# A change to a kernel

A Trainium2 kernel in raw Bass. Each change is traced through the code before it is run; then its result is given, and at the end why.

## The inputs

From the reference program:

~~~python
kernel_name = 'mk_gnn_preln_d4_gnn_r32_a25cd8'
~~~

The reference program's inputs, by name, type and shape:

~~~text
x: float32 [3125, 128]
src: int32 [100000]
dst: int32 [100000]
edge_attr_50: float32 [100000, 50]
edge_type_8: int32 [100000]
edge_weight: float32 [100000]
L0_gnn_W1l: float32 [128, 256]
L0_gnn_b1: float32 [256]
L0_gnn_W1r: float32 [128, 256]
L0_gnn_gamma: float32 [256]
L0_gnn_beta: float32 [256]
L0_gnn_W2l: float32 [256, 128]
L0_gnn_b2: float32 [128]
L0_gnn_W2r: float32 [256, 128]
L1_gnn_mlp_w1: float32 [50, 128]
L1_gnn_mlp_b1: float32 [128]
L1_gnn_mlp_w2: float32 [128, 128]
L1_gnn_mlp_b2: float32 [128]
L1_gnn_lin1_w: float32 [128, 128]
L1_gnn_lin2_w: float32 [128, 128]
L1_gnn_lin2_b: float32 [128]
L1_gnn_lin_w: float32 [128, 128]
L1_gnn_lin_b: float32 [128]
L2_gnn_w1: float32 [8, 128, 128]
L2_gnn_sl1: float32 [128, 128]
L2_gnn_b1: float32 [128]
L2_gnn_w2: float32 [8, 128, 128]
L2_gnn_sl2: float32 [128, 128]
L2_gnn_b2: float32 [128]
L3_gnn_kernel: float32 [128, 128]
L3_gnn_bias: float32 [128]
L3_gnn_skip_weight: float32 [128]
~~~

## The kernel

This version passes the check below. Parts that the changes do not touch are left out, as marked.

~~~python
import concourse.bass as bass
from concourse import mybir
from contextlib import ExitStack
import numpy as np
fp32 = mybir.dt.float32
bf16 = mybir.dt.bfloat16
i32 = mybir.dt.int32
ALU = mybir.AluOpType
ACT = mybir.ActivationFunctionType
AX = mybir.AxisListType
N_NODES = 3125
N_EDGES = 100000
D = 128
H2 = 2
N_GAUSS = 50
N_REL = 8
P = 128
N_TILES = -(-N_NODES // P)
NODES = N_TILES * P
# ... lines 20 to 29 left out
WIN = 64
A_GROUPS = 76
A_TURNS = A_GROUPS // SLOTS
A_WIN = 20
# ... lines 34 to 42 left out
AGG = NODES + WIN
BANK = 512
COLS = [(c, min(BANK, NODES - c)) for c in range(0, NODES, BANK)]
QUADS = [(t, min(4, N_TILES - t)) for t in range(0, N_TILES, 4)]
# ... lines 47 to 50 left out
SELU_SCALE = 1.0507009873554805
SELU_ALPHA = 1.6732632423543772
# ... lines 53 to 58 left out
        self.sem, self.value = sem, 0
    def at(self, n):
        return self.value + n
    def passed(self, n):
        self.value += n
def build_gnn(nc, a, out):
    with ExitStack() as ctx:
        def sb(name, shape, dt=fp32):
            return ctx.enter_context(nc.sbuf_tensor(name, shape, dt))
# ... lines 68 to 77 left out
        h_cols = sb("h_cols", [P, H2, NODES])
        m_cols = sb("m_cols", [P, NODES])
        agg = sb("agg", [P, 2, AGG])
# ... lines 81 to 118 left out
        ident = sb("ident", [P, P])
        ones = sb("ones", [P, P])
        eps_t = sb("eps_t", [P, 1])
        w1lr = sb("w1lr", [P, 2, H2 * D])
# ... lines 123 to 136 left out
        stats = sb("stats", [P, N_TILES, 6])
        mean_var = sb("mean_var", [P, N_TILES, 2])
        ln_std = sb("ln_std", [P, N_TILES])
        inv_count = sb("inv_count", [P, N_TILES])
# ... lines 141 to 159 left out
        ps = [ctx.enter_context(nc.psum_tensor(f"ps{i}", [P, BANK], fp32)) for i in range(8)]
# ... lines 161 to 163 left out
        chain_v = tally("chain_v")
# ... lines 165 to 168 left out
        taken_s = tally("taken_s")
        rows_done = tally("rows_done")
        stored = tally("stored")
        stage_out = [tally(f"stage_out{i}") for i in range(3)]
        prepared = tally("prepared")
        wanted = tally("wanted")
        input_v = tally("input_v")
        m_ready = tally("m_ready")
        z_made = tally("z_made")
        capped_z = tally("capped_z")
        logs_made = tally("logs_made")
        add_made = tally("add_made")
# ... lines 181 to 214 left out
        def link(ins, t, eng):
            ins.then_inc(t.sem, 1)
            t.passed(1)
            eng.wait_ge(t.sem, t.value)
        def prepare():
            with nc.Block() as block:
                @block.sync
                def _(sp):
# ... lines 223 to 228 left out
                    for dst, src in (
                        (w1lr[:, 0, :], a["L0_gnn_W1l"]), (w1lr[:, 1, :], a["L0_gnn_W1r"]),
                        (w2lr[:, :, 0:D], a["L0_gnn_W2l"].rearrange("(c p) m -> p c m", p=P)),
                        (w2lr[:, :, D:2 * D], a["L0_gnn_W2r"].rearrange("(c p) m -> p c m", p=P)),
# ... lines 233 to 242 left out
                        (row_vecs[:, L0_B2, :], a["L0_gnn_b2"][None, :].broadcast_to([P, D])),
                        (row_vecs[:, LIN_B, :], a["L1_gnn_lin_b"][None, :].broadcast_to([P, D])),
                        (row_vecs[:, MLP_B2, :], a["L1_gnn_mlp_b2"][None, :].broadcast_to([P, D])),
# ... lines 246 to 248 left out
                    for i, name in enumerate(("L0_gnn_b1", "L0_gnn_gamma", "L0_gnn_beta")):
                        for c in range(H2):
                            sp.dma_start(bn_vec[:, i, c:c + 1], a[name][c * P:(c + 1) * P, None]).then_inc(loaded.sem, 16)
                            n += 1
                    sp.wait_ge(prepared.sem, 1)
                    sp.dma_start(min_dram[0, :].rearrange("(p j) -> p j", j=2), span[:, 0, :]).then_inc(stored.sem, 16)
                    sp.dma_start(min_dram[1, :].rearrange("(p j) -> p j", j=2), span[:, 1, :]).then_inc(stored.sem, 16)
                    sp.wait_ge(stored.sem, 32)
# ... lines 257 to 261 left out
                def _(pool):
                    link(nc.gpsimd.memset(ident[:, :], 0.0), chain_g, pool)
                    link(nc.gpsimd.affine_select(out=ident[:, :], in_=ident[:, :], compare_op=ALU.not_equal, fill=1.0,
# ... lines 265 to 275 left out
                def _(dve):
                    dve.wait_ge(dst_in.sem, 16)
                    link(nc.vector.tensor_copy(dst_groups, dst_groups_i), chain_v, dve)
                    link(nc.vector.tensor_scalar(dst_lift, dst_groups, 0.0, float(NODES), ALU.is_lt, ALU.mult), chain_v, dve)
                    link(nc.vector.tensor_tensor(dst_lift, dst_lift, dst_groups, ALU.add), chain_v, dve)
                    link(nc.vector.tensor_reduce(span[:, 0, :], dst_lift, AX.X, ALU.min), chain_v, dve)
                    nc.vector.tensor_reduce(span[:, 1, :], dst_groups, AX.X, ALU.max).then_inc(prepared.sem, 1)
# ... lines 283 to 287 left out
                    for first, to, n in ((0, 0, A_MADE), (A_GROUPS, A_MADE, B_MADE)):
                        edges = slice(first * GROUP, (first + n) * GROUP)
                        into = slice(to * GROUP, (to + n) * GROUP)
# ... lines 291 to 293 left out
                        link(nc.vector.tensor_copy(a_src_part[:, into], temp_i), chain_v, dve)
                        link(nc.vector.tensor_scalar(temp_i, src_idx[:, edges], P.bit_length() - 1, None, ALU.arith_shift_right), chain_v, dve)
                        link(nc.vector.tensor_copy(a_src_tile[:, into], temp_i), chain_v, dve)
# ... lines 297 to 308 left out
                    nc.vector.tensor_reduce(span_max[:, 0:1], span_row, AX.X, ALU.max)
                    ab = A_GROUPS + B_GROUPS
                    nc.vector.tensor_reduce(span_max[:, 1:2], span_row[:, 0:A_GROUPS], AX.X, ALU.max)
                    nc.vector.tensor_reduce(span_max[:, 2:3], base_row[:, 0:A_GROUPS], AX.X, ALU.max)
                    nc.vector.tensor_reduce(span_max[:, 3:4], span_row[:, A_GROUPS:ab], AX.X, ALU.max)
                    nc.vector.tensor_reduce(span_max[:, 4:5], base_row[:, A_GROUPS:ab], AX.X, ALU.max)
                    link(nc.vector.tensor_reduce(span_max[:, 5:6], base_row[:, A_GROUPS:ab], AX.X, ALU.min), chain_v, dve)
# ... lines 316 to 319 left out
                    for k, (bound, is_so) in enumerate(((float(WIN), ALU.is_lt), (float(A_WIN), ALU.is_lt), (last_a, ALU.is_le),
# ... lines 321 to 323 left out
                    for k in range(1, 6):
                        link(nc.vector.tensor_tensor(fits[:, k:k + 1], fits[:, k:k + 1], fits[:, k - 1:k], ALU.mult), chain_v, dve)
                    for first, to, n, fit in ((0, 0, A_GROUPS, 2), (A_GROUPS, A_MADE, B_GROUPS, 5)):
                        temp = a_temp[:, 0:n * GROUP]
                        link(nc.vector.tensor_scalar(temp, dst_rel[:, first * GROUP:(first + n) * GROUP], 1.0, fits[:, fit:fit + 1],
                                                     ALU.add, ALU.mult), chain_v, dve)
                        link(nc.vector.tensor_scalar(a_dst_rel[:, to * GROUP:(to + n) * GROUP], temp, -1.0, None, ALU.add), chain_v, dve)
# ... lines 331 to 337 left out
                    link(nc.vector.tensor_scalar(turns_f[:, 0:1], a_fit, float(A_TURNS), None, ALU.mult), chain_v, dve)
                    link(nc.vector.scalar_tensor_tensor(turns_f[:, 2:3], b_fit, float(B_TURNS), turns_f[:, 0:1], ALU.mult, ALU.add), chain_v, dve)
                    for k, less in ((0, A_TAIL), (2, 0)):
                        link(nc.vector.tensor_scalar(turns_f[:, k + 1:k + 2], turns_f[:, k:k + 1], -1.0, float(TURNS - less),
                                                     ALU.mult, ALU.add), chain_v, dve)
# ... lines 343 to 345 left out
            for t, n in ((dst_in, 16), (edges_in, 48), (prepared, 1), (wanted, 1), (stored, 32), (stage_out[0], 32)):
                t.passed(n)
        def node_phase(front=None, residual=None, norm=True, weight=None, layer=None, h_table=False, to_out=False,
                       clear=False, clear_first=False, clear_adjacency=False):
            n_quads = len(QUADS)
            lag = 2 if not norm else 5 if layer is not None else 3
            steps = n_quads + lag + 1
            stage = h_rows[:, :, :].rearrange("p t f -> p (t f)")
            rel_stage = m_cols[:, :]
            if layer is not None and residual is not None:
                rel_stage = h_cols[:, 1, :]
            half = N_REL * D // 2
            ADD, TURNED, PROD = (ps[1], ps[2]), ps[3], ps[4:8]
            full_tiles = N_NODES // P
            def quad(q):
                t, n = QUADS[q]
                return t, n, slice(t * P, (t + n) * P)
            def in_range(q):
                return 0 <= q < n_quads
            with nc.Block() as block:
                @block.tensor
                def _(pe):
                    def tail(q):
                        t, n, _ = quad(q)
                        pe.wait_ge(cols_ready.sem, cols_ready.at(q + 1))
                        if weight is not None:
                            if q >= 4:
                                pe.wait_ge(taken_s.sem, taken_s.at(q - 3))
                            for i in range(n):
                                last = nc.tensor.matmul(PROD[q % 4][:, i * P:(i + 1) * P], h_cols[:, 0, (t + i) * P:(t + i + 1) * P],
                                                        weight, start=True, stop=True)
                            last.then_inc(made_t.sem, 1)
                        if layer is not None:
                            for u in range(t, t + n):
                                if u >= 2:
                                    pe.wait_ge(taken_v.sem, taken_v.at(u - 1))
                                    pe.wait_ge(taken_s.sem, taken_s.at(u - 1))
                                for part in range(2):
                                    last = nc.tensor.matmul(PROD[2 * (u % 2) + part][:, :], h_cols[:, 0, u * P:(u + 1) * P],
                                                            rel_w[:, layer, part * half:(part + 1) * half], start=True, stop=True)
                                last.then_inc(made_t.sem, 1)
                    if front == "softplus":
                        for q in range(n_quads):
                            t, n, cols = quad(q)
                            if q >= 4:
                                pe.wait_ge(m_ready.sem, m_ready.at(q - 3))
                            nc.tensor.matmul(PROD[q % 4][:, 0:n * P], sq_w[:, LIN2, :], agg[:, 0, cols], start=True, stop=True
                                             ).then_inc(z_made.sem, 1)
                    for step in range(steps):
                        q = step
                        if residual is not None and in_range(q):
                            t, n, cols = quad(q)
                            if front != "mean":
                                pe.wait_ge(m_ready.sem, m_ready.at(q + 1))
                            if q >= 2:
                                pe.wait_ge(x_ready.sem, x_ready.at(q - 1))
                            for i in range(n):
                                m = (agg[:, 0, :] if front == "mean" else m_cols)[:, (t + i) * P:(t + i + 1) * P]
                                into = ADD[q % 2][:, i * P:(i + 1) * P]
                                if residual is ident:
                                    last = nc.tensor.transpose(into, m, ident[:, :])
                                else:
                                    last = nc.tensor.matmul(into, m, residual, start=True, stop=True)
                            last.then_inc(add_made.sem, 1)
                        if in_range(q - lag) and (weight is not None or layer is not None):
                            if front == "softplus" and q == lag:
                                pe.wait_ge(m_ready.sem, m_ready.at(n_quads))
                            tail(q - lag)
                        if norm and in_range(q - 2):
                            t, n, cols = quad(q - 2)
# ... lines 416 to 418 left out
                            for i in range(n):
                                last = nc.tensor.transpose(TURNED[:, i * P:(i + 1) * P], h_rows[:, t + i, :], ident[:, :])
                            last.then_inc(turned.sem, 1)
                @block.scalar
                def _(act):
                    nc.scalar.preload_act_table_set("natural_log_exp_and_others")
                    def tail(q):
                        t, n, cols = quad(q)
                        if weight is not None:
                            act.wait_ge(made_t.sem, made_t.at(q + 1))
                            nc.scalar.copy(stage[:, cols], PROD[q % 4][:, 0:n * P]).then_inc(taken_s.sem, 1)
                        if layer is not None:
                            for u in range(t, t + n):
# ... lines 432 to 434 left out
                                o = (u % 3) * N_REL * D + half
                                nc.scalar.copy(rel_stage[:, o:o + half], PROD[2 * (u % 2) + 1][:, :]).then_inc(taken_s.sem, 1)
                    def exponential(q):
                        t, n, cols = quad(q)
                        act.wait_ge(capped_z.sem, capped_z.at(q + 1))
                        nc.scalar.activation(m_cols[:, cols], m_cols[:, cols], ACT.Exp).then_inc(prepared.sem, 1)
                    if front == "softplus":
                        for q in range(n_quads):
                            t, n, cols = quad(q)
                            exponential(q)
                            act.wait_ge(prepared.sem, prepared.at(q + 1))
                            nc.scalar.activation(m_cols[:, cols], m_cols[:, cols], ACT.Ln, bias=ones[:, 0:1]).then_inc(logs_made.sem, 1)
                    for step in range(steps):
                        q = step - 1
                        if front == "selu" and in_range(step):
                            exponential(step)
                        if norm and in_range(q):
                            t, n, cols = quad(q)
# ... lines 453 to 457 left out
                        if norm and in_range(q - 1):
                            t, n, cols = quad(q - 1)
# ... lines 460 to 462 left out
                                                            scale=ln_scale[:, u:u + 1])
                            last.then_inc(rows_done.sem, 1)
                        if in_range(q + 1 - lag) and (weight is not None or layer is not None):
                            tail(q + 1 - lag)
                @block.vector
                def _(dve):
                    def tail(q):
                        t, n, cols = quad(q)
                        for u in range(t, t + n):
                            if u >= 3:
                                dve.wait_ge(stage_out[u % 3].sem, stage_out[u % 3].at(16 * (u // 3)))
                            dve.wait_ge(made_t.sem, made_t.at(u + 1))
                            o = (u % 3) * N_REL * D
                            nc.vector.tensor_copy(rel_stage[:, o:o + half], PROD[2 * (u % 2)][:, :]).then_inc(taken_v.sem, 1)
                    if front == "softplus":
                        for step in range(n_quads + 1):
                            if step < n_quads:
                                t, n, cols = quad(step)
                                dve.wait_ge(z_made.sem, z_made.at(step + 1))
                                nc.vector.tensor_scalar(m_cols[:, cols], PROD[step % 4][:, 0:n * P], vecs[:, LIN2_B:LIN2_B + 1], EXP_CAP,
                                                        ALU.add, ALU.min).then_inc(capped_z.sem, 1)
                            if step:
                                t, n, cols = quad(step - 1)
                                dve.wait_ge(logs_made.sem, logs_made.at(step))
# ... lines 487 to 493 stand in the diff
                            if front == "relu":
                                if norm:
                                    nc.vector.tensor_scalar(into, src, 0.0, None, ALU.max).then_inc(m_ready.sem, 1)
                                else:
                                    nc.vector.tensor_scalar(h_cols[:, 0, cols], src, 0.0, None, ALU.max).then_inc(cols_ready.sem, 1)
# ... lines 499 to 504 stand in the diff
                                dve.wait_ge(add_made.sem, add_made.at(q + 1))
                                xs = x_rows[:, t:t + n, :].rearrange("p t f -> p (t f)")
                                if front == "mean":
                                    for i in range(n):
                                        last = nc.vector.scalar_tensor_tensor(x_rows[:, t + i, :], ADD[q % 2][:, i * P:(i + 1) * P],
                                                                              inv_count[:, t + i:t + i + 1], x_rows[:, t + i, :],
                                                                              ALU.mult, ALU.add)
                                else:
                                    last = nc.vector.tensor_tensor(xs, xs, ADD[q % 2][:, 0:n * P], ALU.add)
                                if norm:
                                    last.then_inc(chain_v.sem, 1)
                                    dve.wait_ge(chain_v.sem, chain_v.at(2 * q + 1))
                                else:
                                    last.then_inc(x_ready.sem, 1)
                            if norm:
                                for u in range(t, t + n):
                                    last = nc.vector.bn_stats(stats[:, u, :], x_rows[:, u, :])
                                last.then_inc(chain_v.sem, 1)
                                dve.wait_ge(chain_v.sem, chain_v.at((2 if residual is not None else 1) * (q + 1)))
                                for u in range(t, t + n):
                                    last = nc.vector.bn_aggr(mean_var[:, u, :], stats[:, u, :])
                                last.then_inc(x_ready.sem, 1)
                        if norm and in_range(q - 1):
                            t, n, cols = quad(q - 1)
                            dve.wait_ge(scale_ready.sem, scale_ready.at(q))
                            nc.vector.scalar_tensor_tensor(ln_shift[:, t:t + n], mean_var[:, t:t + n, 0], -1.0, ln_scale[:, t:t + n],
                                                           ALU.mult, ALU.mult).then_inc(shift_ready.sem, 1)
                        if norm and in_range(q - 2):
# ... lines 533 to 547 stand in the diff
                def _(pool):
                    if clear_first:
                        nc.gpsimd.memset(agg[:, :, :], 0.0)
                    if clear_adjacency:
                        nc.gpsimd.memset(adj_mem[:, :], 0.0)
                    if clear:
                        pool.wait_ge(add_made.sem, add_made.at(n_quads))
                        nc.gpsimd.memset(agg[:, 0, :], 0.0)
                @block.sync
                def _(sp):
                    rows_out = table.rearrange("(t p) f -> p t f", p=P)
                    if h_table or weight is not None:
                        for q0, q1 in ((0, 3), (3, 6), (6, 7)):
                            t0, t1 = QUADS[q0][0], QUADS[q1 - 1][0] + QUADS[q1 - 1][1]
                            if h_table:
                                sp.wait_ge(rows_done.sem, rows_done.at(q1))
                            else:
                                sp.wait_ge(taken_s.sem, taken_s.at(q1))
                            sp.dma_start(rows_out[:, t0:t1, :], h_rows[:, t0:t1, :]).then_inc(stored.sem, 16)
                        sp.wait_ge(stored.sem, stored.at(48))
                    if layer is not None:
                        for t in range(N_TILES):
                            sp.wait_ge(taken_v.sem, taken_v.at(t + 1))
                            sp.wait_ge(taken_s.sem, taken_s.at(t + 1))
                            o = (t % 3) * N_REL * D
                            sp.dma_start(rel_table[t * P * N_REL:(t + 1) * P * N_REL, :].rearrange("(p r) f -> p (r f)", r=N_REL),
                                         rel_stage[:, o:o + N_REL * D]).then_inc(stage_out[t % 3].sem, 16)
                        for i in range(3):
                            sp.wait_ge(stage_out[i].sem, stage_out[i].at(16 * len(range(i, N_TILES, 3))))
                    if to_out:
                        for q in range(n_quads):
                            t, n, _ = quad(q)
                            sp.wait_ge(x_ready.sem, x_ready.at(q + 1))
                            full = min(t + n, full_tiles) - t
                            if full:
                                sp.dma_start(out[t * P:(t + full) * P, :].rearrange("(t p) f -> p t f", p=P),
                                             x_rows[:, t:t + full, :]).then_inc(stored.sem, 16)
                            else:
                                sp.dma_start(out[t * P:N_NODES, :], x_rows[0:N_NODES - t * P, t, :]).then_inc(stored.sem, 16)
                        sp.wait_ge(stored.sem, stored.at(16 * n_quads))
            def count(t, n):
                if n:
                    t.passed(n)
            count(m_ready, n_quads if front in ("softplus", "selu") or (front == "relu" and norm) else 0)
            count(z_made, n_quads if front == "softplus" else 0)
            count(capped_z, n_quads if front in ("softplus", "selu") else 0)
            count(prepared, n_quads if front in ("softplus", "selu") else 0)
            count(logs_made, {"softplus": 1, "selu": 2}.get(front, 0) * n_quads)
            count(add_made, n_quads if residual is not None else 0)
            count(x_ready, n_quads if norm or residual is not None else 0)
            count(chain_v, ((2 if residual is not None else 1) * n_quads) if norm else 0)
            for t in (chain_s, scale_ready, shift_ready, rows_done, turned):
                count(t, n_quads if norm else 0)
            count(cols_ready, n_quads if norm or layer is not None else 0)
            count(made_t, n_quads if weight is not None else N_TILES if layer is not None else 0)
            count(taken_s, n_quads if weight is not None else N_TILES if layer is not None else 0)
            count(taken_v, N_TILES if layer is not None else 0)
            count(stored, 48 if h_table or weight is not None else 16 * n_quads if to_out else 0)
            if layer is not None:
                for i in range(3):
                    stage_out[i].passed(16 * len(range(i, N_TILES, 3)))
        def sage_hidden():
            n_quads = len(QUADS)
            before = h_rows[:, :, :].rearrange("p t f -> p (t f)"), h_cols[:, 1, :]
            pieces = [(c, min(BANK, N_NODES - c)) for c in range(0, N_NODES, BANK)]
# ... lines 613 to 621 stand in the diff
                        if q >= 2:
                            pe.wait_ge(m_ready.sem, m_ready.at(q - 1))
                        nc.tensor.matmul(ps[6 + q % 2][:, 0:n * P], ones[:, :], h_cols[:, 1, t * P:(t + n) * P], start=True, stop=True
                                         ).then_inc(z_made.sem, 1)
                    inverses(0)
                    inverses(1)
                    for q, (t, n) in enumerate(QUADS):
                        cols = slice(t * P, (t + n) * P)
                        pe.wait_ge(m_ready.sem, m_ready.at(q + 1))
                        for f in range(H2):
                            k = q * H2 + f
                            if k >= 6:
                                pe.wait_ge(taken_s.sem, taken_s.at(k - 5))
                            nc.tensor.matmul(ps[k % 6][:, 0:n * P], w1lr[:, 0, f * D:(f + 1) * D], m_cols[:, cols], start=True, stop=False)
                            nc.tensor.matmul(ps[k % 6][:, 0:n * P], w1lr[:, 1, f * D:(f + 1) * D], h_cols[:, 0, cols],
                                             start=False, stop=True).then_inc(made_t.sem, 1)
                        if q + 2 < n_quads:
                            inverses(q + 2)
                    for q, (t, n) in enumerate(QUADS):
                        pe.wait_ge(cols_ready.sem, cols_ready.at(H2 * (q + 1)))
                        if q >= 4:
                            pe.wait_ge(taken_v.sem, taken_v.at(q - 3))
                        for i in range(n):
                            for f in range(H2):
                                last = nc.tensor.matmul(ps[q % 4][:, i * P:(i + 1) * P], h_cols[:, f, (t + i) * P:(t + i + 1) * P],
                                                        w2lr[:, f, 0:D], start=(f == 0), stop=(f == H2 - 1))
                        last.then_inc(turned.sem, 1)
                @block.scalar
                def _(act):
                    nc.scalar.preload_act_table_set("natural_log_exp_and_others")
                    for q, (t, n) in enumerate(QUADS):
                        for f in range(H2):
                            k = q * H2 + f
                            act.wait_ge(made_t.sem, made_t.at(k + 1))
                            nc.scalar.activation(before[f][:, t * P:(t + n) * P], ps[k % 6][:, 0:n * P], ACT.Identity,
                                                 bias=bn_vec[:, 0, f:f + 1]).then_inc(taken_s.sem, 1)
                    act.wait_ge(x_ready.sem, x_ready.at(1))
                    nc.scalar.activation(ln_std[:, 0:H2], mean_var[:, 0:H2, 1], ACT.Ln, bias=eps_t[:, :]).then_inc(chain_s.sem, 1)
                    act.wait_ge(chain_s.sem, chain_s.at(1))
                    nc.scalar.activation(ln_std[:, 0:H2], ln_std[:, 0:H2], ACT.Exp, scale=-0.5).then_inc(scale_ready.sem, 1)
                    act.wait_ge(shift_ready.sem, shift_ready.at(1))
                    for q, (t, n) in enumerate(QUADS):
                        cols = slice(t * P, (t + n) * P)
                        for f in range(H2):
                            nc.scalar.activation(h_cols[:, f, cols], before[f][:, cols], ACT.Relu, bias=ln_shift[:, f:f + 1],
                                                 scale=ln_scale[:, f:f + 1]).then_inc(cols_ready.sem, 1)
                @block.vector
                def _(dve):
                    def means(q):
                        t, n = QUADS[q]
                        cols = slice(t * P, (t + n) * P)
# ... lines 673 to 693 stand in the diff
                                                 .rearrange("p s k -> p (s k)"))
                    last.then_inc(x_ready.sem, 1)
                    dve.wait_ge(scale_ready.sem, scale_ready.at(1))
                    link(nc.vector.tensor_tensor(ln_scale[:, 0:H2], ln_std[:, 0:H2], bn_vec[:, 1, :], ALU.mult), chain_v, dve)
                    link(nc.vector.tensor_tensor(ln_shift[:, 0:H2], mean_var[:, 0:H2, 0], ln_scale[:, 0:H2], ALU.mult), chain_v, dve)
                    nc.vector.tensor_tensor(ln_shift[:, 0:H2], bn_vec[:, 2, :], ln_shift[:, 0:H2], ALU.subtract).then_inc(shift_ready.sem, 1)
                    for q, (t, n) in enumerate(QUADS):
                        cols = slice(t * P, (t + n) * P)
                        dve.wait_ge(turned.sem, turned.at(q + 1))
                        nc.vector.tensor_copy(before[0][:, cols], ps[q % 4][:, 0:n * P]).then_inc(taken_v.sem, 1)
                @block.gpsimd
                def _(pool):
                    pool.wait_ge(m_ready.sem, m_ready.at(n_quads))
                    nc.gpsimd.memset(agg[:, 0, :], 0.0)
                @block.sync
                def _(sp):
                    rows_out = table.rearrange("(t p) f -> p t f", p=P)
                    for q0, q1 in ((0, 3), (3, 6), (6, 7)):
                        t0, t1 = QUADS[q0][0], QUADS[q1 - 1][0] + QUADS[q1 - 1][1]
                        sp.wait_ge(taken_v.sem, taken_v.at(q1))
                        sp.dma_start(rows_out[:, t0:t1, :], h_rows[:, t0:t1, :]).then_inc(stored.sem, 16)
# ... lines 715 to 721 stand in the diff
            link(nc.vector.tensor_scalar(cyc_round, cyc, 12582912.0, None, ALU.add), chain_v, dve)
            link(nc.vector.tensor_scalar(cyc_round, cyc_round, 12582912.0, None, ALU.subtract), chain_v, dve)
            nc.vector.tensor_tensor(cyc, cyc, cyc_round, ALU.subtract).then_inc(input_v.sem, 1)
            dve.wait_ge(edges_in.sem, edges_in.at(16))
            link(nc.vector.tensor_scalar(rel_idx[:, :], src_idx[:, :], float(N_REL), None, ALU.mult), chain_v, dve)
            link(nc.vector.tensor_tensor(rel_idx[:, :], rel_idx[:, :], type_i, ALU.add), chain_v, dve)
            rest = e_weight[:, 0:(A_GROUPS + B_MADE) * GROUP]
            for k in range(3):
                link(nc.vector.tensor_copy(a_weight_b[:, :], rest), chain_v, dve)
                link(nc.vector.tensor_copy(a_weight[:, k, :], a_weight_b[:, :]), chain_v, dve)
                if k < 2:
                    temp = a_temp[:, 0:(A_GROUPS + B_MADE) * GROUP]
                    link(nc.vector.tensor_tensor(temp, rest, a_weight[:, k, :], ALU.subtract), chain_v, dve)
                    rest = temp
            dve.wait_ge(taken_s.sem, taken_s.at(1))
            link(nc.vector.tensor_tensor(cyc, cyc, cyc, ALU.mult), chain_v, dve)
            link(nc.vector.tensor_scalar(e_cut[:, :], cyc, -1.0, 1.0, ALU.mult, ALU.add), chain_v, dve)
            dve.wait_ge(made_t.sem, made_t.at(len(QUADS) + 1))
            link(nc.vector.scalar_tensor_tensor(row_vecs[:, MLP_B2, :], ps[7][:, 0:D], -LN2, row_vecs[:, MLP_B2, :],
                                                ALU.mult, ALU.add), chain_v, dve)
            link(nc.vector.scalar_tensor_tensor(row_vecs[:, LIN_B, :], ps[7][:, D:2 * D], -LN2, row_vecs[:, LIN_B, :],
                                                ALU.mult, ALU.add), chain_v, dve)
            rest = row_vecs[:, MLP_B2, :]
            for k in range(3):
# ... lines 746 to 750 left out
            link(nc.vector.tensor_scalar(b2_left[:, 0, :], b2_parts[:, 0, :], ident[:, 0:1], None, ALU.mult), chain_v, dve)
            for k in (1, 2):
                link(nc.vector.scalar_tensor_tensor(b2_left[:, k % 2, :], b2_parts[:, k, :], ident[:, k:k + 1],
                                                    b2_left[:, (k - 1) % 2, :], ALU.mult, ALU.add), chain_v, dve)
# ... lines 755 to 757 left out
        def aside_scalar(act):
            act.wait_ge(input_v.sem, input_v.at(1))
            nc.scalar.activation(cyc, cyc, ACT.Sin, scale=float(np.pi)).then_inc(taken_s.sem, 1)
        def aside_tensor(pe):
            pe.wait_ge(taken_v.sem, taken_v.at(len(QUADS)))
            nc.tensor.matmul(ps[7][:, 0:D], ones[:, :], sq_w[:, MLP2, :], start=True, stop=True)
            nc.tensor.matmul(ps[7][:, D:2 * D], ones[:, :], sq_w[:, LIN, :], start=True, stop=True).then_inc(made_t.sem, 1)
# ... lines 765 to 769 left out
        def edge_round(source, indices, weights=None, counts=False, filters=False, add_rows=None, start=None, residual=False,
                       by_adjacency=0, build=None, sections=((None, True, None),), save_adjacency=False, load_before=None):
            r, before = rounds[0], spared[0]
# ... lines 773 to 776 left out
            SUMS, W_BANK, Z_BANK = (ps[0], ps[1]), (ps[2], ps[3]), ps[4:8]
            ADJ, A_COUNTS, PRODUCT = (ps[2], ps[3]), (ps[4], ps[5]), (ps[4], ps[5])
# ... lines 779 to 789 left out
            def turns_of(eng):
                left = eng.value_load(turns_i[0:1, 1:2], min_val=TURNS - A_TURNS - A_TAIL, max_val=TURNS - A_TAIL) + A_TAIL
                done = left * (SLOTS * before) + (r - before) * N_GROUPS
# ... lines 793 to 815 left out
            with nc.Block() as block:
# ... lines 817 to 827 left out
                if filters:
                    @block.sync
                    def _(sp):
                        cols = a["attr_cols"]
                        for s in range(SLOTS):
                            sp.dma_start(attr[:, s, :], cols[:, s * G_EDGES:(s + 1) * G_EDGES]).then_inc(attr_in[s].sem, 16)
                        with sp.Fori(1, ATTR_TURNS) as turn:
                            for s in range(SLOTS):
                                sp.wait_ge(z_ready.sem, turn * SLOTS + (s + 1 - SLOTS))
                                sp.dma_start(attr[:, s, :], cols[:, bass.ds(turn * (SLOTS * G_EDGES) + s * G_EDGES, G_EDGES)]
# ... lines 838 to 841 left out
                def _(pe):
                    more = more_windows(pe)
                    skip, left, done = turns_of(pe)
                    if start:
                        for q, (t, n) in enumerate(QUADS):
                            if q >= 2:
                                pe.wait_ge(taken_s.sem, taken_s.at(q - 1))
                            nc.tensor.matmul(ps[6 + q % 2][:, 0:n * P], start[0], h_cols[:, 0, t * P:(t + n) * P], start=True, stop=True
                                             ).then_inc(made_t.sem, 1)
                    if residual:
                        for q, (t, n) in enumerate(QUADS):
                            if q >= 2:
                                pe.wait_ge(taken_v.sem, taken_v.at(q - 1))
                            for i in range(n):
                                for f in range(H2):
                                    last = nc.tensor.matmul(ps[6 + q % 2][:, i * P:(i + 1) * P], h_cols[:, f, (t + i) * P:(t + i + 1) * P],
                                                            w2lr[:, f, D:2 * D], start=(f == 0), stop=(f == H2 - 1))
# ... lines 859 to 863 left out
                    def second_layer(slot, filt_count):
                        pe.wait_ge(filt_ready.sem, filt_count)
                        for j in range(GROUP):
                            wj = W_BANK[slot % 2][:, j * D:(j + 1) * D]
# ... lines 868 to 870 left out
                    def sums(s, hot, hot_for_counts, into, done):
                        for j in range(GROUP):
                            last = nc.tensor.matmul(into[:, 0:WIN], rows[:, s, j, :], hot[:, j, :], start=(j == 0), stop=(j == GROUP - 1))
                        if counts:
                            for j in range(GROUP):
                                last = nc.tensor.matmul(into[:, WIN:2 * WIN], hot_for_counts[0][:, :], hot_for_counts[1][:, j, :],
# ... lines 877 to 892 left out
                    def join_pairs(turn, m):
# ... lines 894 to 896 left out
                        for j in range(GROUP):
                            pairs = pair_hot[m % 2][:, j, :, :].rearrange("p t w -> p (t w)")
                            for k in range(3 if kind else 1):
                                part = weight_hot[m][:, k, j, :] if kind else part_hot[m % 2][:, j, :]
                                last = nc.tensor.matmul(ADJ[m % 2][:, 0:N_TILES * A_WIN], part, pairs, start=(j == 0 and k == 0),
# ... lines 902 to 907 left out
                    def product(k, which):
                        if k >= 2:
                            pe.wait_ge(product_added.sem, product_added.at(k - 1))
                        for t in range(N_TILES):
                            last = nc.tensor.matmul(PRODUCT[k % 2][:, 0:half], h_rows[:, t, :], adj[:, t, which * half:(which + 1) * half],
                                                    start=(t == 0), stop=(t == N_TILES - 1))
# ... lines 914 to 969 left out
                if start:
                    @block.scalar
                    def _(act):
                        for q, (t, n) in enumerate(QUADS):
                            act.wait_ge(made_t.sem, made_t.at(q + 1))
                            nc.scalar.activation(agg[:, 0, t * P:(t + n) * P], ps[6 + q % 2][:, 0:n * P], ACT.Identity,
                                                 bias=start[1], scale=start[2]).then_inc(taken_s.sem, 1)
                        if save_adjacency:
                            act.wait_ge(adj_saved.sem, 16)
                            nc.scalar.copy(adj_mem[:, :], zero_t[:, :].broadcast_to([P, N_TILES * A_COLS])).then_inc(adj_cleared.sem, 1)
# ... lines 980 to 1005 left out
                def _(dve):
# ... lines 1007 to 1014 left out
                    if residual:
                        for q, (t, n) in enumerate(QUADS):
                            dve.wait_ge(made_t.sem, made_t.at(q + 1))
                            xs = x_rows[:, t:t + n, :].rearrange("p t f -> p (t f)")
                            nc.vector.tensor_tensor(xs, xs, ps[6 + q % 2][:, 0:n * P], ALU.add).then_inc(taken_v.sem, 1)
# ... lines 1020 to 1031 left out
                    def cap(slot, count, first=False):
# ... lines 1033 to 1035 left out
                        nc.vector.tensor_scalar(soft[:, slot % 2, :], Z_BANK[slot][:, :], vecs[:, MLP_B1:MLP_B1 + 1], EXP_CAP,
                                                ALU.add, ALU.min).then_inc(z_capped.sem, 1)
                    def softplus(slot, count):
                        dve.wait_ge(ln_ready.sem, count)
                        nc.vector.scalar_tensor_tensor(filt[:, slot, :], Z_BANK[slot][:, :], vecs[:, MLP_B1:MLP_B1 + 1],
                                                       soft[:, slot % 2, :], ALU.add, ALU.max).then_inc(filt_ready.sem, 1)
                    def weigh(turn, s):
# ... lines 1043 to 1045 left out
                        nc.vector.tensor_tensor(msg, msg, W_BANK[s % 2][:, :], ALU.mult).then_inc(weighed.sem, 1)
                    def next_one_hots(turn, at_turn, s):
                        one_hots(onehot[:, s % 2, :, :], iota_f[:, 0:WIN], dst_rel, at_turn * SLOTS + s).then_inc(onehot_ready.sem, 1)
                    def add_sums(turn, at_turn, s, putting=False):
# ... lines 1050 to 1054 left out
                        into = agg[:, 0:planes, bass.ds(column, WIN)]
                        nc.vector.tensor_tensor(into, into, sum_of(SUMS[s % 2]), ALU.add).then_inc(summed.sem, 1)
                        with dve.If(more > 0):
# ... lines 1058 to 1061 left out
                            with dve.Fori(0, more) as w:
# ... lines 1063 to 1069 left out
                                into = agg[:, 0:planes, bass.ds(column, WIN)]
                                nc.vector.tensor_tensor(into, into, sum_of(SUMS[s % 2]), ALU.add).then_inc(more_summed.sem, 1)
# ... lines 1072 to 1093 left out
                    def add_pairs(turn, m):
# ... lines 1095 to 1097 left out
                        into = adj[:, :, bass.ds(column, A_WIN)]
                        nc.vector.tensor_tensor(into, into, ADJ[m % 2][:, 0:N_TILES * A_WIN].rearrange("p (t w) -> p t w", w=A_WIN), ALU.add
                                                ).then_inc(a_added.sem, 1)
                        if counts:
                            dve.wait_ge(summed.sem, turn * SLOTS + done + (m + 3))
                            into = agg[:, 1, bass.ds(column, A_WIN)]
                            nc.vector.tensor_tensor(into, into, A_COUNTS[m % 2][:, 0:A_WIN], ALU.add).then_inc(a_added.sem, 1)
                    def add_product(k, which, first):
                        dve.wait_ge(product_made.sem, product_made.at(k + 1))
                        into = agg[:, 0, first + which * half:first + (which + 1) * half]
                        nc.vector.tensor_tensor(into, into, PRODUCT[k % 2][:, 0:half], ALU.add).then_inc(product_added.sem, 1)
# ... lines 1109 to 1122 left out
                    if start:
                        dve.wait_ge(taken_s.sem, taken_s.at(len(QUADS)))
# ... lines 1125 to 1191 left out
        node_phase(front="mean", residual=ident, weight=sq_w[:, LIN1, :], clear=True)
        edge_round(table, src_idx, weights=e_cut, filters=True, add_rows=LIN_B)
        node_phase(front="softplus", residual=sq_w[:, LIN, :], layer=0, clear_adjacency=True)
        edge_round(rel_table, rel_idx, start=(sq_w[:, SL1, :], vecs[:, R_B1:R_B1 + 1], 1.0), build=(1, 2, 0))
        node_phase(front="relu", norm=False, layer=1)
        edge_round(rel_table, rel_idx, start=(sq_w[:, SL2, :], vecs[:, R_B2:R_B2 + 1], 1.0), build=(1, 1, A_MADE),
                   save_adjacency=True, sections=((B_HEAD, False, None), (None, True, None)))
        node_phase(front="relu", residual=ident, weight=sq_w[:, KER, :])
# ... lines 1200 to 1202 left out
        node_phase(front="selu", residual=ident, norm=False, to_out=True)
# ... lines 1204 to 1235 left out
~~~

## The check

Each version is built for the chip and then run in the instruction-level simulator with its race detector on. The run must end, and the outputs must be finite and agree with the reference within bounds. A version can fail by a data race, a semaphore race, a deadlock, NaN or inf, wrong values, a read of memory that it has not written, or a refusal by the build. The simulator fills memory that was never written with NaN and refuses most reads of bytes that still belong to an earlier tile. The race detector takes semaphore waits and drains, with what follows from them, as order. Queue order serves between TensorE's matmuls and transposes, except in the row-tile case below; on another engine it does not order a compute instruction's write after an earlier compute instruction's read, whatever the distance. It also counts as data races, when nothing orders them, two engines on one PSUM bank and 32-partition quadrant, reads included; two matmuls from different row tiles of one tiling mode into one bank and quadrant; and two Pool instructions in which different Q7 cores both read or both write the same 16 partitions, the cores being counted from each operand's start partition. A wait on an engine's compute instruction covers its earlier compute instructions. Most reads of SBUF or PSUM bytes last written under another tensor's name are refused, padding included.

## Change 1, to the kernel above

~~~diff
--- before.py
+++ after.py
@@ -487,7 +487,7 @@
                                 nc.vector.scalar_tensor_tensor(m_cols[:, cols], PROD[(step - 1) % 4][:, 0:n * P], vecs[:, LIN2_B:LIN2_B + 1],
                                                                m_cols[:, cols], ALU.add, ALU.max).then_inc(m_ready.sem, 1)
                     for step in range(steps):
-                        q = step - 1
+                        q = step - (2 if front == "selu" else 1)
                         if in_range(step):
                             t, n, cols = quad(step)
                             src, into = agg[:, 0, cols], m_cols[:, cols]
@@ -499,6 +499,14 @@
                             if front == "selu":
                                 nc.vector.tensor_scalar(into, src, 0.0, None, ALU.min).then_inc(capped_z.sem, 1)
                                 nc.vector.tensor_scalar(src, src, 0.0, SELU_SCALE, ALU.max, ALU.mult).then_inc(logs_made.sem, 1)
+                        if front == "selu" and in_range(step - 1):
+                            t, n, cols = quad(step - 1)
+                            into = m_cols[:, cols]
+                            dve.wait_ge(prepared.sem, prepared.at(step))
+                            nc.vector.tensor_scalar(into, into, SELU_SCALE * SELU_ALPHA, -SELU_SCALE * SELU_ALPHA,
+                                                    ALU.mult, ALU.add).then_inc(logs_made.sem, 1)
+                            dve.wait_ge(logs_made.sem, logs_made.at(min(2 * step + 1, 2 * n_quads)))
+                            nc.vector.tensor_tensor(into, into, agg[:, 0, cols], ALU.add).then_inc(m_ready.sem, 1)
                         if in_range(q):
                             t, n, cols = quad(q)
                             if residual is not None:
@@ -533,15 +541,6 @@
                             t, n, cols = quad(q - 2)
                             dve.wait_ge(turned.sem, turned.at(q - 1))
                             nc.vector.tensor_copy(h_cols[:, 0, cols], TURNED[:, 0:n * P]).then_inc(cols_ready.sem, 1)
-                        if in_range(step):
-                            t, n, cols = quad(step)
-                            into = m_cols[:, cols]
-                            if front == "selu":
-                                dve.wait_ge(prepared.sem, prepared.at(step + 1))
-                                nc.vector.tensor_scalar(into, into, SELU_SCALE * SELU_ALPHA, -SELU_SCALE * SELU_ALPHA,
-                                                        ALU.mult, ALU.add).then_inc(logs_made.sem, 1)
-                                dve.wait_ge(logs_made.sem, logs_made.at(2 * (step + 1)))
-                                nc.vector.tensor_tensor(into, into, agg[:, 0, cols], ALU.add).then_inc(m_ready.sem, 1)
                         if layer is not None and in_range(q + 1 - lag):
                             tail(q + 1 - lag)
                 @block.gpsimd
@@ -613,9 +612,6 @@
             with nc.Block() as block:
                 @block.tensor
                 def _(pe):
-                    for t in range(N_TILES):
-                        last = nc.tensor.matmul(ps[7][:, t:t + 1], agg[:, 1, t * P:(t + 1) * P], ident[:, 0:1], start=True, stop=True)
-                    last.then_inc(add_made.sem, 1)
                     def inverses(q):
                         t, n = QUADS[q]
                         pe.wait_ge(capped_z.sem, capped_z.at(q + 1))
@@ -673,21 +669,30 @@
                         dve.wait_ge(z_made.sem, z_made.at(q + 1))
                         nc.vector.tensor_tensor(m_cols[:, cols], agg[:, 0, cols], ps[6 + q % 2][:, 0:n * P], ALU.mult
                                                 ).then_inc(m_ready.sem, 1)
-                    dve.wait_ge(add_made.sem, add_made.at(1))
-                    link(nc.vector.tensor_scalar(inv_count[:, :], ps[7][:, 0:N_TILES], 1.0, None, ALU.max), chain_v, dve)
-                    link(nc.vector.reciprocal(inv_count[:, :], inv_count[:, :]), chain_v, dve)
+                    def half_stats(i):
+                        c, n = pieces[i]
+                        for f in range(H2):
+                            dve.wait_ge(taken_s.sem, taken_s.at(i * H2 + f + 1))
+                            last = nc.vector.bn_stats(stats[:, f * len(pieces) + i, :], before[f][:, c:c + n])
+                        return last
                     for q, (t, n) in enumerate(QUADS):
                         eye = ident[:, :].rearrange("p (o c) -> p o c", o=1).broadcast_to([P, n, P])
+                        own = m_cols[:, t * P:(t + n) * P].rearrange("p (t c) -> p t c", c=P)
+                        link(nc.vector.tensor_tensor(own, agg[:, 1, t * P:(t + n) * P].rearrange("p (t c) -> p t c", c=P), eye, ALU.mult),
+                             chain_v, dve)
+                        link(nc.vector.tensor_reduce(inv_count[:, t:t + n], own, AX.X, ALU.add), chain_v, dve)
+                        link(nc.vector.tensor_scalar(inv_count[:, t:t + n], inv_count[:, t:t + n], 1.0, None, ALU.max), chain_v, dve)
+                        link(nc.vector.reciprocal(inv_count[:, t:t + n], inv_count[:, t:t + n]), chain_v, dve)
                         inv = inv_count[:, t:t + n].rearrange("p (t o) -> p t o", o=1).broadcast_to([P, n, P])
                         nc.vector.tensor_tensor(h_cols[:, 1, t * P:(t + n) * P].rearrange("p (t c) -> p t c", c=P), eye, inv, ALU.mult
                                                 ).then_inc(capped_z.sem, 1)
                         if q >= 1:
                             means(q - 1)
+                        if q >= 4:
+                            half_stats(q - 4)
                     means(n_quads - 1)
-                    for i, (c, n) in enumerate(pieces):
-                        for f in range(H2):
-                            dve.wait_ge(taken_s.sem, taken_s.at(i * H2 + f + 1))
-                            last = nc.vector.bn_stats(stats[:, f * len(pieces) + i, :], before[f][:, c:c + n])
+                    for i in range(n_quads - 4, n_quads):
+                        last = half_stats(i)
                     link(last, chain_v, dve)
                     for f in range(H2):
                         last = nc.vector.bn_aggr(mean_var[:, f, :], stats[:, f * len(pieces):(f + 1) * len(pieces), :]
@@ -715,7 +720,7 @@
                     sp.wait_ge(stored.sem, stored.at(48))
             for t, n in ((m_ready, n_quads), (made_t, H2 * n_quads), (taken_s, H2 * n_quads), (cols_ready, H2 * n_quads),
                          (turned, n_quads), (taken_v, n_quads), (chain_s, 1), (x_ready, 1), (scale_ready, 1), (shift_ready, 1),
-                         (stored, 48), (z_made, n_quads), (capped_z, n_quads), (add_made, 1)):
+                         (stored, 48), (z_made, n_quads), (capped_z, n_quads)):
                 t.passed(n)
         def aside_vector(dve):
             link(nc.vector.tensor_scalar(cyc, e_weight[:, :], 1.0 / 20.0, None, ALU.mult), chain_v, dve)
~~~

### Trace

1. The hunks.
- Hunk 1: in `node_phase` on DVE, `q` becomes `step - 2` for "selu"; it moves the waits on `add_made` and the increments of `x_ready`.
- Hunk 2: the SELU finish now treats quad `step - 1`, right after the front ops; it touches `m_cols`, `agg[:, 0]`, `prepared`, `logs_made`, `m_ready`.
- Hunk 3: the old finish at the end of the step is removed, with its waits on `prepared` and `logs_made`.
- Hunk 4: in `sage_hidden`, the 25 count matmuls into `ps[7]` and the `add_made` increment are removed.
- Hunk 5: DVE forms the counts per quad from `agg[:, 1]` and `eye`, with `m_cols` as scratch, into `inv_count`; `half_stats(q - 4)` moves into the loop; the `add_made` wait goes.
- Hunk 6: `(add_made, 1)` leaves the tally.

2. Sizes. `N_TILES` = 25, `QUADS` = (0,4), (4,4), …, (20,4), (24,1), so `n_quads` = 7. The selu call has `norm=False`, so `lag` = 2 and `steps` = 10.

3. Does `min(2 * step + 1, 2 * n_quads)` count the `logs_made` increments correctly? All come from DVE. Call F(s) the front op on `src` and G(s) the new scale op.
- Step 0: F0 → 1.
- Step 1: F1 → 2, G0 → 3; wait min(3,14) = 3.
- Step 2: F2 → 4, G1 → 5; wait 5.
- Step 6: F6 → 12, G5 → 13; wait 13.
- Step 7: no front op; G6 → 14; wait min(15,14) = 14.

Each wait equals the count after G, the last increment issued before it, so only that increment meets it. It also covers F(step-1), the writer of `agg[:, 0, cols]` read by the add. The total of 14 matches `"selu": 2` times 7.

4. Is `prepared.at(step)` the right exponential? ACT `exponential(s)` waits `capped_z.at(s + 1)` and raises `prepared` to s+1. G for quad step-1 needs exponential(step-1), which gives `step`. At step 1, `capped_z` reached 1 in step 0; at step 7 the wait is 7, the last value. The DVE min write of `m_cols` is ordered before G through `capped_z` and then `prepared`.

5. Does the later `q` close a cycle with TensorE? PE quad q waits `m_ready.at(q + 1)`, raised at DVE step q+1 ahead of the residual part, and `x_ready.at(q - 1)`, raised for quad q-2 at DVE step q. DVE waits `add_made.at(q + 1)` at step q+2. Quad 0: `m_ready` 1 at step 1, consumed at step 2. Quad 6: `m_ready` 7 at step 7, `x_ready` 5 at step 6, consumed at step 8, inside 10 steps. `ADD[q % 2]` reuse stays under the `x_ready.at(q - 1)` wait, and the store still sees 7 increments. The other uses of `q` need `norm` or `layer`, both off here. For other fronts `q` is unchanged and the removed block issued nothing.

6. Do the new counts equal the old? Old: out[p] = sum over k of `agg[k, 1, t*P+p]` × `ident[k, 0]`, which is partition 0, column t*P+p. New: `eye` keeps partition p, column t*P+p, and the add over X sums one non-zero term with zeros. They agree if plane 1 holds the same count on every partition. The count matmul writes `into[:, WIN:2 * WIN]` over 128 partitions with `hot_for_counts[0][:, :]` as stationary operand; its definition is left out. The plane is added on all partitions, and `clear_first` zeroes `agg[:, :, :]`; the call that passes it is left out.

7. Are the new operands legal? `own` and the `agg` view are [128, n, 128] in SBUF, both starting at partition 0; `eye` has a step of 0 in a later dim and dim 0 steps one row. The reduce is along the free axis on DVE, [128, n, 128] to [128, n]. `m_cols` is written before it is read, under its own name.

8. Does the scratch use of `m_cols` race? For quad q, `own` is written, then read by the reduce, each under `link`, which waits on `chain_v` at once. `means(q)` writes the same columns in trip q+1, after the link on the reduce of trip q. PE reads `m_cols[:, cols]` only after `m_ready.at(q + 1)`. Trip q writes columns of quad q while PE may read quads up to q-2: disjoint bytes. Earlier users of `m_cols` lie in the previous block; the engines cross block boundaries with no printed wait throughout the kernel, and the boundary code is not printed. `link` advances `chain_v` itself, so its 28 uses in the loop need no tally change.

9. Which banks lose protection with `add_made`? The old wait guarded the read of `ps[7]` counts, now gone. `ps[6 + q % 2]` is now written first by `inverses`, behind `capped_z.at(q + 1)`, and reuse waits `m_ready.at(q - 1)`. Increment in hunk 4, wait and tally in hunks 5 and 6 all leave together, so `add_made` values stay consistent.

10. Can `half_stats(q - 4)` deadlock? At q = 4, i = 0: it waits `taken_s` 1 and 2, which need `made_t` 1, 2, which need `m_ready` 1, raised in trip 1. At q = 6, i = 2: `taken_s` 6 needs PE quad 2, `m_ready` 3 from trip 3; PE first runs `inverses(3)`, needing `capped_z` 4 (trip 3) and `m_ready` 2. `means(5)` in trip 6 needs `inverses(5)`, after PE quad 3 with k = 6, 7 waiting `taken_s` 1, 2 from ACT, which waits only on PE. After the loop i = 3…6 runs, so all 7 `pieces` are covered, the last being (3072, 53) with waits 13 and 14. `stats` slots run to 7 + 6 = 13, below 25.

11. Does the early `bn_stats` race on `h_cols[:, 1]`, which is `before[1]`? Piece i lies in quad i. The chain is: DVE writes the diagonal (`capped_z` i+1), `inverses(i)` reads it (`z_made`), `means(i)` raises `m_ready`, PE raises `made_t`, ACT overwrites and raises `taken_s`, and `half_stats` waits `taken_s.at(i * H2 + f + 1)`. The next DVE write, trip q+1, goes to quad q+1, not q-4. The later ACT Relu write follows `shift_ready`, after `link(last, chain_v, dve)`, which covers all earlier `bn_stats`. `bn_stats` reads SBUF only, so no bank conflict arises.

12. Weighing. Every semaphore count in steps 3 to 5 and 9 to 10 matches, no cycle forms, and each moved read has its wait. The riskiest new access is the reduce's read of `own` followed by the `means(q)` write of the same `m_cols` columns, closed by `link(nc.vector.tensor_reduce(inv_count[:, t:t + n], own, AX.X, ALU.add), chain_v, dve)`. The open point is step 6, whose deciding line is left out; the printed lines show no fault there. The forecast is a pass.

Verdict before the run: it passes the check (chance of passing: 85 in 100).

### Result

The version passed the check.

## Why change 1 passed

A near version failed with a data race:

~~~text
PsumBankConflict: PSUM bank conflict (core 0): DVE READ(ps5) and the earlier PE WRITE(ps5) both use PSUM bank 5, partitions 0-31, and nothing orders them: the earlier instruction is PE instruction #1672 and engine DVE is only synchronized with PE instructions through #1663.
Prior Instruction I-2506 :  PE Matmult out=[dt.float32@ps5_set+12:[[512, 128], [1, 1]]] in=[dt.float32@ident_set:[[128, 128], [1, 1]], dt.float32@agg_set+4800:[[6528, 128], [1, 128]]] start_tensor_calc=True stop_tensor_calc=True tile_size=(128, 128) tile_position=(0, 0) 
[cut]
~~~

From that version to this one (the hunks that bear on the fault; 2 others are left out):

~~~diff
--- before.py
+++ after.py
@@ -613,9 +613,4 @@
                 @block.tensor
                 def _(pe):
-                    def node_counts(q):
-                        t, n = QUADS[q]
-                        for u in range(t, t + n):
-                            last = nc.tensor.matmul(ps[5][:, u:u + 1], agg[:, 1, u * P:(u + 1) * P], ident[:, 0:1], start=True, stop=True)
-                        last.then_inc(add_made.sem, 1)
                     def inverses(q):
                         t, n = QUADS[q]
@@ -625,6 +620,4 @@
                         nc.tensor.matmul(ps[6 + q % 2][:, 0:n * P], ones[:, :], h_cols[:, 1, t * P:(t + n) * P], start=True, stop=True
                                          ).then_inc(z_made.sem, 1)
-                    for q in range(4):
-                        node_counts(q)
                     inverses(0)
                     inverses(1)
@@ -634,11 +627,9 @@
                         for f in range(H2):
                             k = q * H2 + f
-                            if k >= 5:
-                                pe.wait_ge(taken_s.sem, taken_s.at(k - 4))
-                            nc.tensor.matmul(ps[k % 5][:, 0:n * P], w1lr[:, 0, f * D:(f + 1) * D], m_cols[:, cols], start=True, stop=False)
-                            nc.tensor.matmul(ps[k % 5][:, 0:n * P], w1lr[:, 1, f * D:(f + 1) * D], h_cols[:, 0, cols],
+                            if k >= 6:
+                                pe.wait_ge(taken_s.sem, taken_s.at(k - 5))
+                            nc.tensor.matmul(ps[k % 6][:, 0:n * P], w1lr[:, 0, f * D:(f + 1) * D], m_cols[:, cols], start=True, stop=False)
+                            nc.tensor.matmul(ps[k % 6][:, 0:n * P], w1lr[:, 1, f * D:(f + 1) * D], h_cols[:, 0, cols],
                                              start=False, stop=True).then_inc(made_t.sem, 1)
-                        if q + 4 < n_quads:
-                            node_counts(q + 4)
                         if q + 2 < n_quads:
                             inverses(q + 2)
@@ -686,8 +677,11 @@
                         return last
                     for q, (t, n) in enumerate(QUADS):
-                        dve.wait_ge(add_made.sem, add_made.at(q + 1))
-                        link(nc.vector.tensor_scalar(inv_count[:, t:t + n], ps[5][:, t:t + n], 1.0, None, ALU.max), chain_v, dve)
+                        eye = ident[:, :].rearrange("p (o c) -> p o c", o=1).broadcast_to([P, n, P])
+                        own = m_cols[:, t * P:(t + n) * P].rearrange("p (t c) -> p t c", c=P)
+                        link(nc.vector.tensor_tensor(own, agg[:, 1, t * P:(t + n) * P].rearrange("p (t c) -> p t c", c=P), eye, ALU.mult),
+                             chain_v, dve)
+                        link(nc.vector.tensor_reduce(inv_count[:, t:t + n], own, AX.X, ALU.add), chain_v, dve)
+                        link(nc.vector.tensor_scalar(inv_count[:, t:t + n], inv_count[:, t:t + n], 1.0, None, ALU.max), chain_v, dve)
                         link(nc.vector.reciprocal(inv_count[:, t:t + n], inv_count[:, t:t + n]), chain_v, dve)
-                        eye = ident[:, :].rearrange("p (o c) -> p o c", o=1).broadcast_to([P, n, P])
                         inv = inv_count[:, t:t + n].rearrange("p (t o) -> p t o", o=1).broadcast_to([P, n, P])
                         nc.vector.tensor_tensor(h_cols[:, 1, t * P:(t + n) * P].rearrange("p (t c) -> p t c", c=P), eye, inv, ALU.mult
~~~

The weak place is the per-quad count in `sage_hidden`, computed while TensorE keeps running. The near version wrote the counts with `node_counts` into `ps[5][:, u:u + 1]` and read `ps[5][:, t:t + n]` on DVE after `add_made.at(q + 1)`. That wait covers quads up to q only. The message names a DVE read of bank 5 and a PE write at `ps5_set+12`. Its source `agg_set+4800` is `AGG` 3264 + 12 × 128, so column 12, the first matmul of `node_counts(3)`. The read is an earlier quad's, since DVE is synchronized only through PE #1663 and the write is #1672; nine matmuls back from column 12 is column 3, the last of quad 0. The columns are disjoint, but the rule is per bank and 32-partition quadrant. The message states it, and so does the Trainium skill, "PSUM — Partial Sum Buffer": a different address in one bank and quadrant still collides.

The original kernel was safe because one `add_made` increment followed all 25 matmuls into `ps[7]`.

This version has no count bank. DVE multiplies `agg[:, 1, ...]` by `eye` into `own` in SBUF and reduces it. `link(nc.vector.tensor_reduce(inv_count[:, t:t + n], own, AX.X, ALU.add), chain_v, dve)` orders that read before `means(q)` overwrites the same `m_cols` columns. `ps[5]` returns to the `k % 6` rotation, where `taken_s.at(k - 5)` waits for ACT's read of `k - 6`. A chip run is not run.

The trace in hindsight. Steps 8 and 9 decided it: the counts leave PSUM, and the scratch use of `m_cols` is closed by `link`. The recounts hold: `logs_made` waits 3, 5, 13, 14; 28 links; last piece (3072, 53); `stats` slot 13. Step 6 rested on the left-out `hot_for_counts` and the `clear_first` call; the pass settles that the diagonal of `agg[:, 1]` gives the right counts for these inputs. Step 8 rested on unprinted block boundaries for earlier users of `m_cols`; the race detector reported nothing there.

To carry over. When one batch of matmuls with a single wait is split into per-quad pieces, check whether a reader of one piece shares a PSUM bank and quadrant with later matmuls, even at disjoint columns. When the work moves to an SBUF scratch on DVE instead, check that a wait sits between each read of the scratch and its next write.
